# A change to a kernel

A Trainium2 kernel in raw Bass. Each change is traced through the code before it is run; then its result is given, and at the end why.

## The inputs

The reference program's inputs, by name, type and shape:

~~~text
L0_attn_a_x: float32 [2, 1024, 128]
L0_attn_a_time_maa_x: float32 [1, 1, 128]
L0_attn_a_time_maa_w: float32 [1, 1, 128]
L0_attn_a_time_maa_k: float32 [1, 1, 128]
L0_attn_a_time_maa_v: float32 [1, 1, 128]
L0_attn_a_time_maa_r: float32 [1, 1, 128]
L0_attn_a_maa_w1: float32 [128, 128]
L0_attn_a_maa_w2: float32 [4, 32, 128]
L0_attn_a_decay_w1: float32 [128, 64]
L0_attn_a_decay_w2: float32 [64, 128]
L0_attn_a_time_decay: float32 [1, 1, 128]
L0_attn_a_time_faaaa: float32 [1, 16, 1, 1, 8]
L0_attn_a_Wr: float32 [128, 128]
L0_attn_a_Wk: float32 [128, 128]
L0_attn_a_Wv: float32 [128, 128]
L0_attn_a_Wo: float32 [128, 128]
L0_attn_a_ln_g: float32 [128]
L0_attn_a_ln_b: float32 [128]
L0_attn_b_w_qkv: float32 [3072, 128]
L0_attn_b_w_out: float32 [128, 1024]
L0_attn_b_b_out: float32 [128]
L0_ffn_gate_w: float32 [128, 32]
L0_ffn_shared_gate_w: float32 [128, 256]
L0_ffn_shared_up_w: float32 [128, 256]
L0_ffn_shared_down_w: float32 [256, 128]
L0_ffn_routed_gate_w: float32 [32, 128, 256]
L0_ffn_routed_up_w: float32 [32, 128, 256]
L0_ffn_routed_down_w: float32 [32, 256, 128]
~~~

## The kernel

This version passes the check below. Parts that the changes do not touch are left out, as marked.

~~~python
from contextlib import ExitStack
import concourse.bass as bass
from concourse import mybir
F32 = mybir.dt.float32
BF16 = mybir.dt.bfloat16
I32 = mybir.dt.int32
U32 = mybir.dt.uint32
ALU = mybir.AluOpType
ACT = mybir.ActivationFunctionType
AX = mybir.AxisListType.X
P = 128
C = 128
BATCH = 2
SEQ = 1024
TOK = BATCH * SEQ
TILES = TOK // P
CHUNK = 512
CT = CHUNK // P
STEPS = TOK // CHUNK
HALVES = SEQ // CHUNK
EPS = 1e-5
ARENA = 24000
CREDIT = 1
HEADS_A = 16
N_A = C // HEADS_A
DECAY = 64
MIX = 32
HEADS_B = 16
D_B = 64
PAIRS = HEADS_B * D_B // P
LEVELS = 5
COARSE = sum(TOK // 2 ** (l + 1) for l in range(1, LEVELS + 1))
OCT = 1024
SUB = OCT // P
EXPERTS = 32
INNER = 256
WROW = 2 * INNER + INNER // P * C
SLOTS = 48
assert SLOTS >= TOK // P + EXPERTS - 1 and SLOTS % 4 == 0
CONST = {}
_at = 0
for _n, _w in [("ident", P), ("head_ones", P), ("later", P), ("expert_rank", EXPERTS),
               ("tile_reset", EXPERTS * TILES), ("slot_no", SLOTS), ("tile_start", TILES),
               ("mask_causal", 32), ("mask_block", 32), ("half", TILES), ("pick", N_A * P)]:
    CONST[_n] = (_at, _w)
    _at += _w
CONST_COLS = _at
class Chain:
    def __init__(self, eng, sem):
        self.eng, self.sem, self.n, self.moving = eng, sem, 0, 0
    def __call__(self, ins):
        ins.then_inc(self.sem, 1)
        self.n += 1
        self.eng.wait_ge(self.sem, self.moving + self.n)
    def enter(self, i, per):
        self.moving, self.start, self.per = i * per, self.n, per
    def leave(self, times):
        assert self.n - self.start == self.per, (self.n - self.start, self.per)
        self.moving, self.n = 0, self.start + self.per * times
def hybrid_block(nc, w, out):
    with ExitStack() as ctx:
        def sb(name, shape, dt=F32):
            return ctx.enter_context(nc.sbuf_tensor(name, shape, dt))
        def sem(name):
            return ctx.enter_context(nc.semaphore(name))
        psum = ctx.enter_context(nc.psum_tensor("psum", [P, 8 * 512], F32))
        bank = [psum[:, i * 512:i * 512 + 512] for i in range(8)]
# ... lines 68 to 80 left out
        def carve(n):
            at = used[0]
            used[0] += n
            assert used[0] <= ARENA, used[0]
            return arena[:, at:at + n]
        def constant(name):
            at, width = CONST[name]
            return const[:, at:at + width]
        ident = constant("ident")
        (maa_x, maa_w, maa_k, maa_v, maa_r, t_decay, faaaa, ln_g, ln_b) = (vectors[:, i:i + 1] for i in range(9))
        sorted_x = nc.dram_tensor("sorted_x", (SLOTS * P, C), F32, kind="Internal").ap()
        sorted_y = nc.dram_tensor("sorted_y", (SLOTS * P, C), F32, kind="Internal").ap()
# ... lines 93 to 97 left out
        def tiles_of(ap):
            return ap.rearrange("p (a b) -> p a b", b=C)
        def over(col):
            return col.unsqueeze(2).to_broadcast([P, CT, C])
        mean, var, rstd = (stat[:, CT * i:CT * i + CT] for i in range(3))
        def norm_first(dve, chain, src, centred, square):
            chain(dve.reduce_sum(mean, src, AX))
            chain(dve.scalar_tensor_tensor(tiles_of(centred), over(mean), -1.0 / C, src, ALU.mult, ALU.add))
            chain(dve.tensor_tensor(square, centred, centred, ALU.mult))
            chain(dve.reduce_sum(var, tiles_of(square), AX))
            dve.tensor_scalar(var, var, 1.0 / C, EPS, ALU.mult, ALU.add).then_inc(ln_var, 1)
        def norm_last(dve, centred, target, n):
            dve.wait_ge(ln_rstd, n + 1)
            return dve.tensor_tensor(tiles_of(target), tiles_of(centred), over(rstd), ALU.mult)
        def norm(dve, chain, src, centred, square, target, n, free):
            norm_first(dve, chain, src, centred, square)
            free()
            return norm_last(dve, centred, target, n)
        def norm_power(pool, n):
            pool.wait_ge(ln_var, n + 1)
            pool.tensor_tensor(rstd, var, constant("half")[:, 0:CT], ALU.pow).then_inc(ln_rstd, 1)
# ... lines 119 to 142 left out
        XT_BANK, MISC, FRONT, ROWED, YB, OB = bank[0], bank[1], bank[2:4], bank[4:6], bank[6], bank[7]
        credited = [s[n] for n in "diag kv xf tf o y_done yn_t yn_copied rkv g diag_in state xs d added".split()]
        def a_pe(pe):
            pe.wait_ge(s["weights"], 1)
            pe.wait_ge(loaded, LOADS * 16)
            pe.matmul(MISC[:, 0:1], constant("head_ones"), t_decay, start=True, stop=True).then_inc(s["decay_in"], 1)
            def turn_x(g, half):
                pe.wait_ge(s["xn"], 2 * (g - half) + half + 1)
                if half == 0:
                    pe.wait_ge(s["yn_copied"], g + CREDIT)
                else:
                    pe.wait_ge(s["xs"], g + CREDIT)
                for t in range(CT):
                    i = pe.transpose(XT_BANK[:, t * P:t * P + P], a_norm[2][:, t * C:t * C + C], ident)
                i.then_inc(s["xt"], 1)
            def mix_in(g, half):
                pe.wait_ge(s["xxx"], g + 1)
                pe.wait_ge(s["d"], g + CREDIT)
                pe.matmul(MISC[:, :], w1, a_xxx, start=True, stop=True).then_inc(s["mix_in"], 1)
            def mix_out(g, half, f):
                if f == 0:
                    pe.wait_ge(s["mix"], g + 1)
                if f < 2:
                    pe.wait_ge(s["rkv"], 3 * g + CREDIT)
                else:
                    pe.wait_ge(s["tf"], 4 * g + f - 1 + CREDIT)
                pe.matmul(FRONT[f % 2][:, :], w2[f * MIX:f * MIX + MIX, :], a_mix[f * MIX:f * MIX + MIX, :],
                          start=True, stop=True).then_inc(s["wf"], 1)
            def decay_hidden(g, half):
                pe.wait_ge(s["xf"], 4 * g + 1 + CREDIT)
                pe.matmul(MISC[0:DECAY, :], dw1, a_in[half][0], start=True, stop=True).then_inc(s["decay_in"], 1)
            def project(g, half, n):
                pe.wait_ge(s["xf"], 4 * g + n + 2 + CREDIT)
                if n == 0:
                    pe.wait_ge(s["tf"], 4 * g + 4 + CREDIT)
                if n == 2:
                    pe.wait_ge(s["rkv"], 3 * g + 1 + CREDIT)
                at = (1, 2, 0)[n]
                pe.matmul(FRONT[n % 2][:, :], wrkvo[:, at * C:at * C + C], a_in[half][n + 1],
                          start=True, stop=True).then_inc(s["proj"], 1)
            def decay_out(g, half):
                pe.wait_ge(s["th"], g + 1)
                pe.matmul(MISC[:, :], dw2_mean[0:DECAY, :], a_th[0:DECAY, :], start=True, stop=True)\
                  .then_inc(s["dlog"], 1)
# ... lines 187 to 203 left out
            def turn_y(g, half):
                pe.wait_ge(s["y"], g + 1)
                if half == 0:
                    pe.wait_ge(s["xs"], g + 2 + CREDIT)
                else:
                    pe.wait_ge(s["yn_copied"], g + CREDIT)
                for t in range(CT):
                    i = pe.transpose(XT_BANK[:, t * P:t * P + P], a_y[:, t * P:t * P + P], ident)
                i.then_inc(s["yt"], 1)
            def turn_back(g, half):
                pe.wait_ge(s["xn"], 2 * (g - half) + half + 3)
                for t in range(CT):
                    i = pe.transpose(XT_BANK[:, t * P:t * P + P], a_norm[2][:, t * C:t * C + C], ident)
                i.then_inc(s["yn_t"], 1)
            def project_y(g, half):
                pe.wait_ge(s["yn_copied"], g + 1 + CREDIT)
                pe.wait_ge(s["diag"], 2 - half + g + CREDIT)
                pe.wait_ge(s["added"], g + CREDIT)
                for t in range(CT):
                    i = pe.matmul(OB[:, t * C:t * C + C], a_ynt[:, t * P:t * P + P], wrkvo[:, 3 * C:4 * C],
                                  start=True, stop=True)
                i.then_inc(s["o"], 1)
# ... lines 226 to 266 left out
            def copy_x(g, half):
                act.wait_ge(s["xt"], g + 1)
                act.wait_ge(s["xf"], 4 * (g - half) + CREDIT)
                if half:
                    act.wait_ge(s["xs"], g + CREDIT)
                    act.activation(a_x[1][:, 0:1], a_x[0][:, CHUNK:CHUNK + 1], ACT.Copy)
                act.activation(a_x[half][:, 1:CHUNK + 1], XT_BANK[:, :], ACT.Copy).then_inc(s["xs"], 1)
            def mix(g, half):
                act.wait_ge(s["mix_in"], g + 1)
                act.activation(a_mix, MISC[:, :], ACT.Tanh).then_inc(s["mix"], 1)
# ... lines 277 to 285 left out
            def copy_diagonal(g, half):
                act.wait_ge(s["diag_in"], g + 1 + CREDIT)
                act.activation(a_diag, OB[:, :], ACT.Copy).then_inc(s["diag"], 1)
            def copy_y(g, half):
                act.wait_ge(s["yn_t"], g + 1 + CREDIT)
                act.wait_ge(s["o"], g + CREDIT)
                act.activation(a_ynt, XT_BANK[:, :], ACT.Identity, scale=ln_g, bias=ln_b)\
                   .then_inc(s["yn_copied"], 1)
# ... lines 294 to 308 left out
            def add_x(g, half, f):
                pool.wait_ge(s["tf"], 4 * g + f + 1 + CREDIT)
                x = a_in[half][f]
                pool.tensor_tensor(x, x, a_x[half][:, 1:CHUNK + 1], ALU.add).then_inc(s["xf"], 1)
# ... lines 313 to 354 left out
            def norm_x(g, half):
                def free():
                    if half == 0:
                        dve.wait_ge(s["yn_t"], g + CREDIT)
                    else:
                        dve.wait_ge(s["xt"], g)
                norm(dve, chain, tiles_of(x_tok[:, bass.ds(g * CHUNK, CHUNK)]), a_norm[0], a_norm[1], a_norm[2],
                     2 * (g - half) + half, free).then_inc(s["xn"], 1)
            def shift(g, half):
                dve.wait_ge(s["xs"], g + 1 + CREDIT)
                x = a_x[half][:, 1:CHUNK + 1]
                chain(dve.tensor_tensor(a_xx, a_x[half][:, 0:CHUNK], x, ALU.subtract))
                dve.scalar_tensor_tensor(a_xxx, a_xx, maa_x, x, ALU.mult, ALU.add).then_inc(s["xxx"], 1)
            def mix(g, half, f):
                dve.wait_ge(s["wf"], 4 * g + f + 1)
                dve.scalar_tensor_tensor(a_in[half][f], FRONT[f % 2][:, :], (maa_w, maa_k, maa_v, maa_r)[f], a_xx,
                                         ALU.add, ALU.mult).then_inc(s["tf"], 1)
            def first_states(g, half):
                dve.wait_ge(s["g"], N_A * g + CREDIT)
                if half == 0:
                    chain(dve.memset(a_state[:, :, 0], 0.0))
                else:
                    chain(dve.tensor_copy(a_state[:, :, 0], a_state[:, :, CHUNK]))
# ... lines 378 to 397 left out
            def outputs(g, half):
                dve.wait_ge(s["y_done"], N_A * g + N_A + CREDIT)
                dve.wait_ge(s["dv"], g + 1)
                dve.tensor_tensor(a_y, YB[:, :], a_diag, ALU.add).then_inc(s["y"], 1)
            def norm_y_first(g, half):
                dve.wait_ge(s["yt"], g + 1)
                norm_first(dve, chain, tiles_of(XT_BANK[:, :]), a_norm[0], a_norm[1])
            def norm_y_last(g, half):
                if half == 0:
                    dve.wait_ge(s["xt"], g + 2)
                else:
                    dve.wait_ge(s["yn_t"], g + CREDIT)
                norm_last(dve, a_norm[0], a_norm[2], 2 * (g - half) + half + 2).then_inc(s["xn"], 1)
            def add_output(g, half):
                dve.wait_ge(s["o"], g + 1 + CREDIT)
                chunk = x_tok[:, bass.ds(g * CHUNK, CHUNK)]
                dve.tensor_tensor(chunk, chunk, OB[:, :], ALU.add).then_inc(s["added"], 1)
# ... lines 415 to 469 left out
        LN_F, LN_B = [2 * STEPS, 4 * STEPS], 3 * STEPS
# ... lines 471 to 481 left out
            def step(c, stages):
                for stage, d in stages:
                    if not isinstance(c, int) or c + d >= 0:
                        stage(c + d)
# ... lines 486 to 496 left out
            def turn(c):
                g = c + STEPS * k
                pe.wait_ge(t["xn"], g + 1)
                pe.wait_ge(t["xt_copied"], g + CREDIT)
                for i in range(CT):
                    mm = pe.transpose(bank[0][:, i * P:i * P + P], f_norm[2][:, i * C:i * C + C], ident)
                mm.then_inc(t["xt"], 1)
# ... lines 504 to 512 left out
            def shared_in(c):
                g = c + STEPS * k
                pe.wait_ge(t["h"], 2 * g + CREDIT)
                for n in (0, 2, 1, 3):
                    pe.matmul(bank[2 + n][:, :], shared_up[:, n * P:n * P + P], f_xt_all[:, bass.ds(c * CHUNK, CHUNK)],
                              start=True, stop=True).then_inc(t["shared"], 1)
# ... lines 519 to 539 left out
            def find(stage):
                def load(s, j):
                    expert_at[stage] = pe.value_load(f_slot_at[0:1, bass.ds(s, 1)], min_val=0,
                                                     max_val=(EXPERTS - 1) * WROW)
                return load
            def turn_in(s, j):
                n = SLOTS * k + s
                pe.wait_ge(slot_in[j], 16 * (SLOTS // 4 * k + 1) + 4 * (s - j))
                pe.wait_ge(t["gxt"], n - 1 + CREDIT)
                pe.transpose(bank[j % 2][:, 0:P], f_gx[j], ident).then_inc(t["gx_t"], 1)
            def gate_up(s, j):
                n = SLOTS * k + s
                w_up = experts[:, bass.ds(expert_at["up"], 2 * INNER)]
                pe.wait_ge(t["gxt"], n + 1 + CREDIT)
                pe.wait_ge(t["sh"], n - 1 + CREDIT)
                pe.matmul(bank[2 + j % 2][:, :], f_gxt[j % 2], w_up, start=True, stop=True)\
                  .then_inc(t["gu"], 1)
            def turn_h(s, j):
                n = SLOTS * k + s
                pe.wait_ge(t["sh"], n + 1 + CREDIT)
                pe.wait_ge(t["sht"], n - 1 + CREDIT)
                for half in range(2):
                    mm = pe.transpose(bank[4 + j % 2][:, half * P:half * P + P], f_sh[j % 2][:, half * P:half * P + P], ident)
                mm.then_inc(t["sh_t"], 1)
# ... lines 564 to 574 left out
        def slots(eng, stages):
            lead = max(d for _, d in stages)
            lag = min(d for _, d in stages)
            first, last = 4, SLOTS - 4
            def step(s, j):
                for stage, d in stages:
                    if isinstance(s, int) and not 0 <= s + d < SLOTS:
                        continue
                    stage(s + d, (j + d) % 4)
            for s in range(-lead, first):
                step(s, s % 4)
            with eng.Fori(first // 4, last // 4) as i:
                for j in range(4):
                    step(i * 4 + j, j)
            for s in range(last, SLOTS - lag):
                step(s, s % 4)
        def f_act(act, k):
            def copy_x(c):
                g = c + STEPS * k
                act.wait_ge(t["xt"], g + 1 + CREDIT)
                if not isinstance(g, int) or g > 0:
                    act.wait_ge(t["logits"], g)
                act.activation(f_xt, bank[0][:, :], ACT.Copy)
                act.activation(f_xt_all[:, bass.ds(c * CHUNK, CHUNK)], bank[0][:, :], ACT.Copy).then_inc(t["xt_copied"], 1)
            def gate_shared(c):
                g = c + STEPS * k
                for n in range(2):
                    act.wait_ge(t["shared"], 4 * g + 2 * n + 1)
                    act.wait_ge(t["h"], 2 * g + CREDIT)
                    act.activation(f_gated[n], bank[2 + n][:, :], ACT.Silu).then_inc(t["gated"], 1)
# ... lines 605 to 608 left out
            def copy_in(s, j):
                n = SLOTS * k + s
                act.wait_ge(t["gx_t"], n + 1 + CREDIT)
                act.wait_ge(t["gu"], n - 1 + CREDIT)
                act.activation(f_gxt[j % 2], bank[j % 2][:, 0:P], ACT.Copy).then_inc(t["gxt"], 1)
            def gate(s, j):
                n = SLOTS * k + s
                act.wait_ge(t["gu"], n + 1 + CREDIT)
                act.wait_ge(t["sh"], n - 1 + CREDIT)
                act.activation(f_sg[j % 2], bank[2 + j % 2][:, 0:INNER], ACT.Silu).then_inc(t["sg"], 1)
            def copy_y(s, j):
                n = SLOTS * k + s
                act.wait_ge(t["y"], STEPS * (k + 1) + n + 1 + CREDIT)
                act.wait_ge(slot_out[j], 16 * (SLOTS // 4) * k + 4 * (s - j) + CREDIT)
                act.activation(f_gy[j], bank[6 + j % 2][:, 0:C], ACT.Copy).then_inc(t["y_copied"], 1)
            slots(act, [(copy_in, 1), (gate, 0), (copy_y, -2)])
        def f_dve(dve, chain, k):
            def norm_chunk(c):
                g = c + STEPS * k
                def free():
                    dve.wait_ge(t["xt"], g + CREDIT)
                    dve.wait_ge(t["xs"], g + CREDIT)
                chunk = x_tok[:, bass.ds(c * CHUNK, CHUNK)]
                norm(dve, chain, tiles_of(chunk), f_norm[0], f_norm[1], f_norm[2], c + LN_F[k], free).then_inc(t["xn"], 1)
            def route(c):
                g = c + STEPS * k
# ... lines 635 to 648 left out
            def product_shared(c):
                g = c + STEPS * k
                dve.wait_ge(t["y"], g + SLOTS * k + CREDIT)
                for n in range(2):
                    dve.wait_ge(t["shared"], 4 * g + 2 * n + 2)
                    dve.wait_ge(t["gated"], 2 * g + n + 1 + CREDIT)
                    dve.tensor_tensor(f_h[n], f_gated[n], bank[4 + n][:, :], ALU.mult).then_inc(t["h"], 1)
            def add_shared(c):
                g = c + STEPS * k
                chunk = x_tok[:, bass.ds(c * CHUNK, CHUNK)]
                dve.wait_ge(t["y"], g + SLOTS * k + 1 + CREDIT)
                dve.tensor_tensor(chunk, chunk, bank[6][:, :], ALU.add).then_inc(t["down"], 1)
# ... lines 661 to 687 left out
            def product(s, j):
                n = SLOTS * k + s
                dve.wait_ge(t["sg"], n + 1 + CREDIT)
                dve.wait_ge(t["sh_t"], n - 1 + CREDIT)
                dve.tensor_tensor(f_sh[j % 2], f_sg[j % 2], bank[2 + j % 2][:, INNER:2 * INNER], ALU.mult)\
                   .then_inc(t["sh"], 1)
            def copy_h(s, j):
                n = SLOTS * k + s
                dve.wait_ge(t["sh_t"], n + 1 + CREDIT)
                dve.wait_ge(t["y"], STEPS * (k + 1) + n - 1 + CREDIT)
                dve.tensor_copy(f_sht[j % 2], bank[4 + j % 2][:, 0:INNER]).then_inc(t["sht"], 1)
            slots(dve, [(copy_h, -1), (product, 0)])
            dve.wait_ge(t["down"], STEPS * (k + 1) + CREDIT)
        def add_experts(dve, k, c):
            dve.wait_ge(gathered[c], 16 * CT * (k + 1))
            part = slice(c * CHUNK, c * CHUNK + CHUNK)
            return dve.tensor_tensor(x_tok[:, part], x_tok[:, part], f_back[:, part], ALU.add)
        def f_pool(pool, k):
            def power(c):
                norm_power(pool, c + LN_F[k])
            def keep_x(c):
                pool.wait_ge(t["xn"], c + STEPS * k + 1)
                pool.tensor_copy(f_xs[:, bass.ds(c * CHUNK, CHUNK)], f_norm[2]).then_inc(t["xs"], 1)
            chunks(pool, [(power, 1), (keep_x, 1)])
            x3 = f_xs.rearrange("p (i c) -> p i c", c=C)
            pool.wait_ge(t["xs"], STEPS * (k + 1) + CREDIT)
            pool.wait_ge(t["scored"], k + 1 + CREDIT)
            pool.tensor_tensor(x3, x3, f_score.unsqueeze(2).to_broadcast([P, TILES, C]), ALU.mult).then_inc(t["scaled"], 1)
            pool.wait_ge(t["scaled"], k + 1)
            pool.wait_ge(t["placed"], k + 1)
# ... lines 718 to 723 left out
        def gather(pool, c):
            for i in range(c * CT, c * CT + CT):
                pool.indirect_dma_start(out=f_back[:, i * C:i * C + C], out_offset=None, in_=sorted_y,
                                        in_offset=bass.IndirectOffsetOnAxis(ap=f_row[:, i:i + 1], axis=0))\
                    .then_inc(gathered[c], 16)
        def f_sp(sp, k):
            sp.wait_ge(scattered, 16 * TILES * (k + 1))
            def fetch(s, j):
                n = SLOTS * k + s
                if not isinstance(n, int) or n >= 4:
                    sp.wait_ge(t["gx_t"], n - 3 + CREDIT)
                sp.dma_start(f_gx[j], sorted_x[bass.ds(s * P, P), :]).then_inc(slot_in[j], 16)
            def store(s, j):
                sp.wait_ge(t["y_copied"], SLOTS * k + s + 1 + CREDIT)
                sp.dma_start(sorted_y[bass.ds(s * P, P), :], f_gy[j]).then_inc(slot_out[j], 16)
            slots(sp, [(fetch, 3), (store, -3)])
        used[0] = 0
        b_x = carve(TOK)
        b_odd, b_even = carve(OCT), carve(OCT)
        b_q, b_k = carve(OCT), carve(OCT)
        b_v = [carve(SUB * 3 * D_B).rearrange("p (i c) -> p i c", c=3 * D_B) for _ in range(2)]
        b_s, b_st = carve(2 * SUB * 32), carve(2 * SUB * 32)
        b_max = carve(2 * SUB)
        b_wide = [carve(2 * SUB * P).rearrange("p (s q) -> p s q", q=P) for _ in range(2)]
        b_yt = carve(TOK)
        pools_at = used[0]
        b_at = carve(TOK)
        b_yc, b_ac = carve(OCT), carve(OCT)
        b_yn = carve(TOK)
        b_w, b_w_next = carve(3 * P), carve(3 * P)
        b_wo = carve(C)
        b_bias = carve(C)
        b_norm = [b_q[:, 0:CHUNK], b_q[:, CHUNK:OCT], b_k[:, 0:CHUNK]]
        b_pool, at = [b_x], pools_at
        for level in range(1, LEVELS + 1):
            b_pool.append(arena[:, at:at + TOK // 2 ** level])
            at += TOK // 2 ** level
        FIRST_OF = [sum(TOK // 2 ** (l + 1) for l in range(1, level)) for level in range(1, LEVELS + 2)]
        h = {n: sem("b_" + n) for n in (
            "xn xt x pooled packed ready w_copied proj q_out s_done masked st expd av y_out a_out summed divided normed o acc").split()}
        w_in, wo_in, bias_in = sem("b_w_in"), sem("b_wo_in"), sem("b_bias_in")
        credited += [h[n] for n in "xt x q_out s_done masked expd av y_out a_out summed divided normed o acc".split()]
        def attention(eng, order, chain=None, per=0):
            lead, lag = max(d for _, d in order), min(d for _, d in order)
            def step(p, k):
                for stage, d in order:
                    u = 3 * p + k + d
                    if isinstance(u, int) and not 0 <= u < 3 * PAIRS:
                        continue
                    stage(p + (k + d) // 3, (k + d) % 3, u, (k + d) % 2)
            for k in range(-lead, 6):
                step(0, k)
            with eng.Fori(1, PAIRS // 2 - 1) as i:
                if chain:
                    chain.enter(i - 1, per)
                for k in range(6):
                    step(2 * i, k)
            if chain:
                chain.leave(PAIRS // 2 - 2)
            for k in range(6 - lag):
                step(PAIRS - 2, k)
        def by_head(name, head):
            rows = slice(0, D_B) if (name == "y") == (head == 0) else slice(D_B, P)
            return psum[rows, (4 + 2 * head) * 512:(6 + 2 * head) * 512]
        def outputs_used(eng, p, o):
            if isinstance(p, int) and p == 0:
                return
            eng.wait_ge(h["normed"], (2 * p + o - 1 if o < 2 else 2 * p) + CREDIT)
        def b_columns(o, odd):
            return b_x[:, o * OCT:o * OCT + OCT] if o < 2 else (b_odd if odd else b_even)
        def b_pe(pe):
            with pe.Fori(0, STEPS) as c:
                pe.wait_ge(h["xn"], c + 1)
                pe.wait_ge(h["x"], c + CREDIT)
                for i in range(CT):
                    mm = pe.transpose(bank[0][:, i * P:i * P + P], b_norm[2][:, i * C:i * C + C], ident)
                mm.then_inc(h["xt"], 1)
            pe.wait_ge(h["x"], STEPS + CREDIT)
            pe.wait_ge(h["packed"], 1)
            pe.wait_ge(h["ready"], 1)
            def project_qk(p, o, u, r):
                if o == 0:
                    pe.wait_ge(h["w_copied"], p + 1)
                if o == 1 and (not isinstance(p, int) or p >= 2):
                    pe.wait_ge(h["acc"], 4 * (p - 1) + CREDIT)
                for n in range(4):
                    if not isinstance(u, int) or u > 0 or n > 0:
                        pe.wait_ge(h["q_out"], 6 * u + n - 1 + CREDIT)
                    pe.matmul(bank[n % 2][:, :], b_w[:, n // 2 * P:n // 2 * P + P],
                              b_columns(o, n < 2)[:, n % 2 * 512:n % 2 * 512 + 512],
                              start=True, stop=True).then_inc(h["proj"], 1)
            def project_v(p, o, u, r):
                for i in range(SUB):
                    if i % 4 == 0:
                        pe.wait_ge(h["q_out"], 6 * u + 3 + i // 4 + CREDIT)
                    if i == 5:
                        pe.wait_ge(h["masked"], u + CREDIT)
                    mm = pe.matmul(bank[i // 4][:, i % 4 * P:i % 4 * P + P], b_columns(o, False)[:, i * P:i * P + P],
                                   b_w[:, 2 * P:3 * P], start=True, stop=True)
                    if i % 4 == 3:
                        mm.then_inc(h["proj"], 1)
            def scores(p, o, u, r):
                for i in range(SUB):
                    for half in range(2):
                        for head in range(2):
                            rows = slice(head * D_B, head * D_B + D_B)
                            tok = slice(i * P + 64 * half, i * P + 64 * half + 64)
                            mm = pe.matmul(bank[2 + head][64 * half:64 * half + 64, i * 64:i * 64 + 64],
                                           b_q[rows, tok], b_k[rows, tok], start=True, stop=True)
                mm.then_inc(h["s_done"], 1)
            def weighted(p, o, u, r):
                pe.wait_ge(h["expd"], u + 1 + CREDIT)
                pe.wait_ge(h["q_out"], 6 * u + 6 + CREDIT)
                pe.wait_ge(h["y_out"], 2 * u + CREDIT)
                pe.wait_ge(h["a_out"], 2 * u + CREDIT)
                for head in range(2):
                    for i in range(SUB):
                        mm = pe.matmul(bank[4 + 2 * head + i // 4][:, i % 4 * P:i % 4 * P + P],
                                       b_v[r][:, i, head * D_B:head * D_B + P], b_wide[r][:, head * SUB + i, :],
                                       start=True, stop=True)
                mm.then_inc(h["av"], 1)
            def project_out(p, o, u, r):
                if o != 2:
                    return
                pe.wait_ge(h["normed"], 2 * p + 2 + CREDIT)
                pe.wait_ge(wo_in, 16 * p + 16)
                last = isinstance(u, int) and u + 4 >= 3 * PAIRS
                pe.wait_ge(h["q_out"], (18 * PAIRS if last else 6 * (u + 4) + 6) + CREDIT)
                for i in range(TILES):
                    if i % 4 == 0 and i >= 8:
                        pe.wait_ge(h["acc"], 4 * p + i // 4 - 1 + CREDIT)
                    mm = pe.matmul(bank[i // 4 % 2][:, i % 4 * C:i % 4 * C + C], b_yn[:, i * P:i * P + P], b_wo,
                                   start=True, stop=True)
                    if i % 4 == 3:
                        mm.then_inc(h["o"], 1)
            attention(pe, [(project_qk, 1), (project_v, 1), (scores, 1), (project_out, -3), (weighted, 0)])
        def b_act(act):
            with act.Fori(0, STEPS) as c:
                act.wait_ge(h["xt"], c + 1 + CREDIT)
                act.activation(b_x[:, bass.ds(c * CHUNK, CHUNK)], bank[0][:, :], ACT.Copy).then_inc(h["x"], 1)
            for level in range(1, LEVELS + 1):
                act.wait_ge(h["pooled"], level)
                n = TOK // 2 ** (level + 1)
                blocks = b_pool[level].rearrange("p (g two i) -> p g two i", two=2, i=16)
                for side, dst, scale in ((0, b_even, 1.0), (1, b_odd, 0.25 ** level)):
                    i = act.activation(dst[:, FIRST_OF[level - 1]:FIRST_OF[level - 1] + n]
                                       .rearrange("p (g i) -> p g i", i=16), blocks[:, :, side, :], ACT.Copy, scale=scale)
            i.then_inc(h["packed"], 1)
            act.wait_ge(h["ready"], 1)
            def copy_weights(p):
                act.wait_ge(w_in, 16 * p + 16)
                act.activation(b_w, b_w_next, ACT.Copy).then_inc(h["w_copied"], 1)
            def copy_bank(u, n):
                act.wait_ge(h["proj"], 6 * u + n + 1)
                dst = (b_q, b_k)[n // 2][:, n % 2 * 512:n % 2 * 512 + 512]
                act.activation(dst, bank[n % 2][:, :], ACT.Copy, scale=(D_B ** -0.5, 1.0)[n // 2]).then_inc(h["q_out"], 1)
            def copy_q(p, o, u, r):
                act.wait_ge(h["s_done"], u + CREDIT)
                for n in range(2):
                    copy_bank(u, n)
            def copy_k(p, o, u, r):
                for n in range(2, 4):
                    copy_bank(u, n)
            def copy_v(p, o, u, r):
                act.wait_ge(h["av"], (max(u - 1, 0) if isinstance(u, int) else u - 1) + CREDIT)
                heads = b_v[r].rearrange("p i (a d) -> p i a d", d=D_B)[:, :, 0:3:2, :]
                for n in range(2):
                    act.wait_ge(h["proj"], 6 * u + 5 + n)
                    act.activation(heads[:, 4 * n:4 * n + 4],
                                   bank[n][:, :].rearrange("p (i a d) -> p i a d", a=2, d=D_B), ACT.Copy)\
                       .then_inc(h["q_out"], 1)
                if o == 2 and not (isinstance(u, int) and u == 3 * PAIRS - 1):
                    copy_weights(p + 1)
            def exponents(p, o, u, r):
                act.wait_ge(h["st"], u + 1)
                act.wait_ge(h["av"], (max(u - 1, 0) if isinstance(u, int) else u - 1) + CREDIT)
                for j in range(4):
                    q = slice(32 * j, 32 * j + 32)
                    i = act.activation(b_wide[r][q, :, q], b_st[q, :].rearrange("p (s q) -> p s q", q=32), ACT.Exp)
                i.then_inc(h["expd"], 1)
            def copy_y(p, o, u, r):
                act.wait_ge(h["av"], u + 1 + CREDIT)
                outputs_used(act, p, o)
                dst = b_yt[:, o * OCT:o * OCT + OCT] if o < 2 else b_yc
                for head in range(2):
                    act.activation(dst[head * D_B:head * D_B + D_B, :], by_head("y", head), ACT.Copy).then_inc(h["y_out"], 1)
            copy_weights(0)
            attention(act, [(copy_q, 1), (copy_k, 1), (copy_y, -1), (exponents, 0), (copy_v, 1)])
        def b_dve(dve, chain):
            for c in range(STEPS):
                chain(add_experts(dve, 0, c))
                norm(dve, chain, tiles_of(x_tok[:, c * CHUNK:c * CHUNK + CHUNK]), *b_norm, c + LN_B,
                     lambda: dve.wait_ge(h["xt"], c + CREDIT)).then_inc(h["xn"], 1)
            dve.wait_ge(h["x"], STEPS + CREDIT)
            chain(dve.memset(b_odd[:, COARSE:OCT], 0.0))
            chain(dve.memset(b_even[:, COARSE:OCT], 0.0))
            for level in range(1, LEVELS + 1):
                two = b_pool[level - 1].rearrange("p (n two) -> p n two", two=2)
                dve.tensor_tensor(b_pool[level], two[:, :, 0], two[:, :, 1], ALU.add).then_inc(h["pooled"], 1)
                dve.wait_ge(h["pooled"], level)
            dve.wait_ge(bias_in, 16)
            x3 = x_tok[:, :].rearrange("p (i c) -> p i c", c=C)
            chain(dve.tensor_tensor(x3, x3, b_bias.unsqueeze(1).to_broadcast([P, TILES, C]), ALU.add))
            dve.wait_ge(h["packed"], 1)
            def soften(p, o, u, r):
                mask = constant("mask_causal" if o < 2 else "mask_block")
                s3 = b_s.rearrange("p (s k) -> p s k", k=32)
                dve.wait_ge(h["s_done"], u + 1 + CREDIT)
                if not isinstance(u, int) or u > 0:
                    dve.wait_ge(h["st"], u)
                for j in range(4):
                    rows = slice(32 * j, 32 * j + 32)
                    blocks = psum[rows, 2 * 512:4 * 512].rearrange("p (s k) -> p s k", k=64)[:, :, j % 2 * 32:j % 2 * 32 + 32]
                    i = dve.tensor_tensor(s3[rows], blocks, mask[rows].unsqueeze(1).to_broadcast([32, 2 * SUB, 32]), ALU.add)
                i.then_inc(h["masked"], 1)
                dve.wait_ge(h["masked"], u + 1 + CREDIT)
                chain(dve.reduce_max(b_max, s3, AX))
                chain(dve.tensor_tensor(s3, s3, b_max.unsqueeze(2).to_broadcast([P, 2 * SUB, 32]), ALU.subtract))
                dve.wait_ge(h["expd"], u + CREDIT)
                dve.transpose(b_st, b_s).then_inc(h["st"], 1)
            def copy_sums(p, o, u, r):
                dve.wait_ge(h["av"], u + 1 + CREDIT)
                outputs_used(dve, p, o)
                dst = b_at[:, o * OCT:o * OCT + OCT] if o < 2 else b_ac
                for head in range(2):
                    if o < 2:
                        i = dve.tensor_scalar(dst[head * D_B:head * D_B + D_B, :], by_head("a", head), 1e-8, None, ALU.add)
                    else:
                        i = dve.tensor_copy(dst[head * D_B:head * D_B + D_B, :], by_head("a", head))
                    i.then_inc(h["a_out"], 1)
            def divide(batch):
                def stage(p, o, u, r):
                    if o == 2:
                        if batch == 0:
                            dve.wait_ge(h["summed"], p + 1 + CREDIT)
                        part = b_at[:, batch * OCT:batch * OCT + OCT]
                        dve.reciprocal(part, part).then_inc(h["divided"], 1)
                return stage
            def gather_out(p, o, u, r):
                if o != 2:
                    return
                for n in range(4):
                    dve.wait_ge(h["o"], 4 * p + n + 1 + CREDIT)
                    part = slice(n * 512, n * 512 + 512)
                    dve.tensor_tensor(x_tok[:, part], x_tok[:, part], bank[n % 2][:, :], ALU.add).then_inc(h["acc"], 1)
            attention(dve, [(divide(0), -1), (divide(1), -2), (soften, 1), (gather_out, -3), (copy_sums, 0)], chain, 6 * 2)
            dve.wait_ge(h["acc"], 4 * PAIRS + CREDIT)
        def b_pool_engine(pool):
            gather(pool, 0)
            for c in range(STEPS):
                if c + 1 < STEPS:
                    gather(pool, c + 1)
                norm_power(pool, c + LN_B)
            for r in range(2):
                pool.memset(b_wide[r], 0.0)
                i = pool.memset(b_v[r][:, :, D_B:2 * D_B], 1.0)
            i.then_inc(h["ready"], 1)
            chain = Chain(pool, pool_chain)
            def join(p, o, u, r):
                if o != 2:
                    return
                for sums in (True, False):
                    pool.wait_ge(h["a_out" if sums else "y_out"], 2 * u + 2 + CREDIT)
                    fine, coarse = (b_at, b_ac) if sums else (b_yt, b_yc)
                    for level in range(1, LEVELS + 1):
                        span = 2 ** level
                        at, count = FIRST_OF[level - 1], TOK // (2 * span)
                        dst = fine.rearrange("p (g c s) -> p g c s", c=32, s=span)[:, :, 16:32, span - 1]
                        i = pool.tensor_tensor(dst, dst, coarse[:, at:at + count].rearrange("p (g c) -> p g c", c=16), ALU.add)
                        if sums and level == LEVELS:
                            i.then_inc(h["summed"], 1)
                        else:
                            chain(i)
            def scale(p, o, u, r):
                if o != 2:
                    return
                pool.wait_ge(h["o"], 4 * p + CREDIT)
                for b in range(BATCH):
                    part = slice(b * OCT, b * OCT + OCT)
                    pool.wait_ge(h["divided"], 2 * p + b + 1 + CREDIT)
                    pool.tensor_tensor(b_yn[:, part], b_yt[:, part], b_at[:, part], ALU.mult).then_inc(h["normed"], 1)
            attention(pool, [(join, 0), (scale, 0)], chain, 2 * (2 * LEVELS - 1))
        def b_sp(sp):
            def weights_in(p):
                sp.dma_start(b_w_next.rearrange("p (n c) -> p n c", c=P), w["w_qkv"][bass.ds(p, 1)].rearrange("a c n j -> (a c) n j"))\
                  .then_inc(w_in, 16)
            def out_weights_in(p):
                sp.dma_start(b_wo, w["w_out"][bass.ds(p, 1)].rearrange("a c j -> (a c) j")).then_inc(wo_in, 16)
            sp.wait_ge(h["xn"], 1)
            sp.dma_start(b_bias, w["b_out"].to_broadcast([P, C])).then_inc(bias_in, 16)
            weights_in(0)
            out_weights_in(0)
            sp.wait_ge(h["w_copied"], 1)
            weights_in(1)
            with sp.Fori(2, PAIRS) as p:
                sp.wait_ge(h["w_copied"], p)
                weights_in(p)
                sp.wait_ge(h["o"], 4 * (p - 1) + CREDIT)
                out_weights_in(p - 1)
            sp.wait_ge(h["o"], 4 * (PAIRS - 1) + CREDIT)
            out_weights_in(PAIRS - 1)
        final = sem("final")
# ... lines 1026 to 1032 left out
        LOADS, LATER_LOADS = len(loads), len(later)
        EXPERT_LOADS = 8
        @block.sync
        def _(sp):
# ... lines 1037 to 1039 left out
            for dst, src in loads:
                sp.dma_start(dst, src).then_inc(loaded, 16)
            for dst, src in later:
                sp.dma_start(dst, src).then_inc(loaded_later, 16)
            for i in range(EXPERT_LOADS):
                part = slice(i * EXPERTS * WROW // EXPERT_LOADS, (i + 1) * EXPERTS * WROW // EXPERT_LOADS)
                sp.dma_start(experts[:, part], w["experts"][:, part]).then_inc(loaded_experts, 16)
            sp.wait_ge(zero_row, 1)
            sp.dma_start(sorted_x.rearrange("(s p) c -> p s c", p=P), zeros[:, :].unsqueeze(1).to_broadcast([P, SLOTS, C]))\
# ... lines 1049 to 1058 left out
        def _(pe):
            a_pe(pe)
            f_pe(pe, 0)
            b_pe(pe)
            f_pe(pe, 1)
        @block.scalar
        def _(act):
            a_act(act)
            f_act(act, 0)
            b_act(act)
            f_act(act, 1)
# ... lines 1070 to 1082 left out
        def _(dve):
            chain = a_dve(dve)
            f_dve(dve, chain, 0)
            b_dve(dve, chain)
            f_dve(dve, chain, 1)
            for c in range(STEPS):
                add_experts(dve, 1, c).then_inc(final, 1)
# ... lines 1090 to 1092 left out
    def put(name, value):
        at, width = CONST[name]
        c[:, at:at + width] = np.broadcast_to(value, (P, width))
# ... lines 1096 to 1112 left out
def kernel(**inputs):
# ... lines 1114 to 1143 left out
    for name, v in laid.items():
        v = np.ascontiguousarray(v)
        arrays["in_" + name] = v
        aps[name] = nc.dram_tensor("in_" + name, v.shape, mybir.dt.from_np(v.dtype), kind="ExternalInput").ap()
    out = nc.dram_tensor("out_0", (TILES, P, C), F32, kind="ExternalOutput").ap()
# ... lines 1149 to 1152 left out
~~~

## The check

Each version is built for the chip and then run in the instruction-level simulator with its race detector on. The run must end, and the outputs must be finite and agree with the reference within bounds. A version can fail by a data race, a semaphore race, a deadlock, NaN or inf, wrong values, a read of memory that it has not written, or a refusal by the build. The simulator fills memory that was never written with NaN and refuses most reads of bytes that still belong to an earlier tile. The race detector takes semaphore waits and drains, with what follows from them, as order. Queue order serves between TensorE's matmuls and transposes, except in the row-tile case below; on another engine it does not order a compute instruction's write after an earlier compute instruction's read, whatever the distance. It also counts as data races, when nothing orders them, two engines on one PSUM bank and 32-partition quadrant, reads included; two matmuls from different row tiles of one tiling mode into one bank and quadrant; and two Pool instructions in which different Q7 cores both read or both write the same 16 partitions, the cores being counted from each operand's start partition. A wait on an engine's compute instruction covers its earlier compute instructions. Most reads of SBUF or PSUM bytes last written under another tensor's name are refused, padding included.

## Change 1, to the kernel above

~~~diff
--- before.py
+++ after.py
@@ -3,6 +3,7 @@
 from concourse import mybir
 F32 = mybir.dt.float32
 BF16 = mybir.dt.bfloat16
+F16 = mybir.dt.float16
 I32 = mybir.dt.int32
 U32 = mybir.dt.uint32
 ALU = mybir.AluOpType
@@ -35,6 +36,7 @@
 EXPERTS = 32
 INNER = 256
 WROW = 2 * INNER + INNER // P * C
+LIFT = 64.0
 SLOTS = 48
 assert SLOTS >= TOK // P + EXPERTS - 1 and SLOTS % 4 == 0
 CONST = {}
@@ -738,8 +740,12 @@
                 sp.dma_start(sorted_y[bass.ds(s * P, P), :], f_gy[j]).then_inc(slot_out[j], 16)
             slots(sp, [(fetch, 3), (store, -3)])
         used[0] = 0
-        b_x = carve(TOK)
-        b_odd, b_even = carve(OCT), carve(OCT)
+        def halves(a):
+            both = a.bitcast(F16)
+            n = both.shape[-1] // 2
+            return both[:, 0:n], both[:, n:2 * n]
+        b_x = halves(carve(TOK))
+        b_coarse = halves(carve(2 * OCT))
         b_q, b_k = carve(OCT), carve(OCT)
         b_v = [carve(SUB * 3 * D_B).rearrange("p (i c) -> p i c", c=3 * D_B) for _ in range(2)]
         b_s, b_st = carve(2 * SUB * 32), carve(2 * SUB * 32)
@@ -750,17 +756,19 @@
         b_at = carve(TOK)
         b_yc, b_ac = carve(OCT), carve(OCT)
         b_yn = carve(TOK)
-        b_w, b_w_next = carve(3 * P), carve(3 * P)
+        b_w, b_w_next = [halves(carve(3 * P)) for _ in range(2)], carve(3 * P)
+        x_full, coarse_full = b_yn, b_yt
+        odd_full, even_full = coarse_full[:, 0:OCT], coarse_full[:, OCT:2 * OCT]
         b_wo = carve(C)
         b_bias = carve(C)
         b_norm = [b_q[:, 0:CHUNK], b_q[:, CHUNK:OCT], b_k[:, 0:CHUNK]]
-        b_pool, at = [b_x], pools_at
+        b_pool, at = [x_full], pools_at
         for level in range(1, LEVELS + 1):
             b_pool.append(arena[:, at:at + TOK // 2 ** level])
             at += TOK // 2 ** level
         FIRST_OF = [sum(TOK // 2 ** (l + 1) for l in range(1, level)) for level in range(1, LEVELS + 2)]
         h = {n: sem("b_" + n) for n in (
-            "xn xt x pooled packed ready w_copied proj q_out s_done masked st expd av y_out a_out summed divided normed o acc").split()}
+            "xn xt x x_low pooled packed high split ready w_high w_split proj q_out s_done masked st expd av y_out a_out summed divided normed o acc").split()}
         w_in, wo_in, bias_in = sem("b_w_in"), sem("b_wo_in"), sem("b_bias_in")
         credited += [h[n] for n in "xt x q_out s_done masked expd av y_out a_out summed divided normed o acc".split()]
         def attention(eng, order, chain=None, per=0):
@@ -789,8 +797,11 @@
             if isinstance(p, int) and p == 0:
                 return
             eng.wait_ge(h["normed"], (2 * p + o - 1 if o < 2 else 2 * p) + CREDIT)
-        def b_columns(o, odd):
-            return b_x[:, o * OCT:o * OCT + OCT] if o < 2 else (b_odd if odd else b_even)
+        PARTS = ((0, 0), (1, 0), (0, 1))
+        def b_columns(o, odd, part):
+            if o < 2:
+                return b_x[part][:, o * OCT:o * OCT + OCT]
+            return b_coarse[part][:, 0:OCT] if odd else b_coarse[part][:, OCT:2 * OCT]
         def b_pe(pe):
             with pe.Fori(0, STEPS) as c:
                 pe.wait_ge(h["xn"], c + 1)
@@ -799,27 +810,33 @@
                     mm = pe.transpose(bank[0][:, i * P:i * P + P], b_norm[2][:, i * C:i * C + C], ident)
                 mm.then_inc(h["xt"], 1)
             pe.wait_ge(h["x"], STEPS + CREDIT)
-            pe.wait_ge(h["packed"], 1)
+            pe.wait_ge(h["x_low"], STEPS)
             pe.wait_ge(h["ready"], 1)
             def project_qk(p, o, u, r):
                 if o == 0:
-                    pe.wait_ge(h["w_copied"], p + 1)
+                    pe.wait_ge(h["w_split"], p + 1)
+                if isinstance(u, int) and u == 2:
+                    pe.wait_ge(h["split"], 1)
                 if o == 1 and (not isinstance(p, int) or p >= 2):
                     pe.wait_ge(h["acc"], 4 * (p - 1) + CREDIT)
                 for n in range(4):
                     if not isinstance(u, int) or u > 0 or n > 0:
                         pe.wait_ge(h["q_out"], 6 * u + n - 1 + CREDIT)
-                    pe.matmul(bank[n % 2][:, :], b_w[:, n // 2 * P:n // 2 * P + P],
-                              b_columns(o, n < 2)[:, n % 2 * 512:n % 2 * 512 + 512],
-                              start=True, stop=True).then_inc(h["proj"], 1)
+                    for i, (a, b) in enumerate(PARTS):
+                        mm = pe.matmul(bank[n % 2][:, :], b_w[(r + o) % 2][a][:, n // 2 * P:n // 2 * P + P],
+                                       b_columns(o, n < 2, b)[:, n % 2 * 512:n % 2 * 512 + 512],
+                                       start=(i == 0), stop=(i == 2))
+                    mm.then_inc(h["proj"], 1)
             def project_v(p, o, u, r):
                 for i in range(SUB):
                     if i % 4 == 0:
                         pe.wait_ge(h["q_out"], 6 * u + 3 + i // 4 + CREDIT)
                     if i == 5:
                         pe.wait_ge(h["masked"], u + CREDIT)
-                    mm = pe.matmul(bank[i // 4][:, i % 4 * P:i % 4 * P + P], b_columns(o, False)[:, i * P:i * P + P],
-                                   b_w[:, 2 * P:3 * P], start=True, stop=True)
+                    for n, (a, b) in enumerate(PARTS):
+                        mm = pe.matmul(bank[i // 4][:, i % 4 * P:i % 4 * P + P],
+                                       b_columns(o, False, b)[:, i * P:i * P + P],
+                                       b_w[(r + o) % 2][a][:, 2 * P:3 * P], start=(n == 0), stop=(n == 2))
                     if i % 4 == 3:
                         mm.then_inc(h["proj"], 1)
             def scores(p, o, u, r):
@@ -860,40 +877,43 @@
         def b_act(act):
             with act.Fori(0, STEPS) as c:
                 act.wait_ge(h["xt"], c + 1 + CREDIT)
-                act.activation(b_x[:, bass.ds(c * CHUNK, CHUNK)], bank[0][:, :], ACT.Copy).then_inc(h["x"], 1)
+                act.activation(x_full[:, bass.ds(c * CHUNK, CHUNK)], bank[0][:, :], ACT.Copy)
+                act.activation(b_x[0][:, bass.ds(c * CHUNK, CHUNK)], bank[0][:, :], ACT.Copy).then_inc(h["x"], 1)
             for level in range(1, LEVELS + 1):
-                act.wait_ge(h["pooled"], level)
+                act.wait_ge(h["pooled"], level + 1)
                 n = TOK // 2 ** (level + 1)
                 blocks = b_pool[level].rearrange("p (g two i) -> p g two i", two=2, i=16)
-                for side, dst, scale in ((0, b_even, 1.0), (1, b_odd, 0.25 ** level)):
+                for side, dst, scale in ((0, even_full, 1.0), (1, odd_full, LIFT * 0.25 ** level)):
                     i = act.activation(dst[:, FIRST_OF[level - 1]:FIRST_OF[level - 1] + n]
                                        .rearrange("p (g i) -> p g i", i=16), blocks[:, :, side, :], ACT.Copy, scale=scale)
             i.then_inc(h["packed"], 1)
+            act.wait_ge(h["packed"], 1)
+            act.activation(b_coarse[0], coarse_full, ACT.Copy).then_inc(h["high"], 1)
             act.wait_ge(h["ready"], 1)
-            def copy_weights(p):
+            def high_weights(p, parity):
                 act.wait_ge(w_in, 16 * p + 16)
-                act.activation(b_w, b_w_next, ACT.Copy).then_inc(h["w_copied"], 1)
-            def copy_bank(u, n):
+                act.activation(b_w[parity][0], b_w_next, ACT.Copy, scale=LIFT).then_inc(h["w_high"], 1)
+            def copy_bank(u, n, scale):
                 act.wait_ge(h["proj"], 6 * u + n + 1)
                 dst = (b_q, b_k)[n // 2][:, n % 2 * 512:n % 2 * 512 + 512]
-                act.activation(dst, bank[n % 2][:, :], ACT.Copy, scale=(D_B ** -0.5, 1.0)[n // 2]).then_inc(h["q_out"], 1)
+                act.activation(dst, bank[n % 2][:, :], ACT.Copy, scale=scale).then_inc(h["q_out"], 1)
             def copy_q(p, o, u, r):
                 act.wait_ge(h["s_done"], u + CREDIT)
                 for n in range(2):
-                    copy_bank(u, n)
+                    copy_bank(u, n, D_B ** -0.5 / (LIFT if o < 2 else LIFT * LIFT))
             def copy_k(p, o, u, r):
                 for n in range(2, 4):
-                    copy_bank(u, n)
+                    copy_bank(u, n, 1 / LIFT)
             def copy_v(p, o, u, r):
                 act.wait_ge(h["av"], (max(u - 1, 0) if isinstance(u, int) else u - 1) + CREDIT)
                 heads = b_v[r].rearrange("p i (a d) -> p i a d", d=D_B)[:, :, 0:3:2, :]
                 for n in range(2):
                     act.wait_ge(h["proj"], 6 * u + 5 + n)
                     act.activation(heads[:, 4 * n:4 * n + 4],
-                                   bank[n][:, :].rearrange("p (i a d) -> p i a d", a=2, d=D_B), ACT.Copy)\
-                       .then_inc(h["q_out"], 1)
-                if o == 2 and not (isinstance(u, int) and u == 3 * PAIRS - 1):
-                    copy_weights(p + 1)
+                                   bank[n][:, :].rearrange("p (i a d) -> p i a d", a=2, d=D_B), ACT.Copy,
+                                   scale=1 / LIFT).then_inc(h["q_out"], 1)
+                if o == 0 and not (isinstance(p, int) and p == PAIRS - 1):
+                    high_weights(p + 1, (r + 1) % 2)
             def exponents(p, o, u, r):
                 act.wait_ge(h["st"], u + 1)
                 act.wait_ge(h["av"], (max(u - 1, 0) if isinstance(u, int) else u - 1) + CREDIT)
@@ -907,7 +927,8 @@
                 dst = b_yt[:, o * OCT:o * OCT + OCT] if o < 2 else b_yc
                 for head in range(2):
                     act.activation(dst[head * D_B:head * D_B + D_B, :], by_head("y", head), ACT.Copy).then_inc(h["y_out"], 1)
-            copy_weights(0)
+            act.wait_ge(h["split"], 1)
+            high_weights(0, 0)
             attention(act, [(copy_q, 1), (copy_k, 1), (copy_y, -1), (exponents, 0), (copy_v, 1)])
         def b_dve(dve, chain):
             for c in range(STEPS):
@@ -915,16 +936,25 @@
                 norm(dve, chain, tiles_of(x_tok[:, c * CHUNK:c * CHUNK + CHUNK]), *b_norm, c + LN_B,
                      lambda: dve.wait_ge(h["xt"], c + CREDIT)).then_inc(h["xn"], 1)
             dve.wait_ge(h["x"], STEPS + CREDIT)
-            chain(dve.memset(b_odd[:, COARSE:OCT], 0.0))
-            chain(dve.memset(b_even[:, COARSE:OCT], 0.0))
+            chain(dve.memset(odd_full[:, COARSE:OCT], 0.0))
+            dve.memset(even_full[:, COARSE:OCT], 0.0).then_inc(h["pooled"], 1)
             for level in range(1, LEVELS + 1):
                 two = b_pool[level - 1].rearrange("p (n two) -> p n two", two=2)
                 dve.tensor_tensor(b_pool[level], two[:, :, 0], two[:, :, 1], ALU.add).then_inc(h["pooled"], 1)
-                dve.wait_ge(h["pooled"], level)
+                dve.wait_ge(h["pooled"], level + 1)
             dve.wait_ge(bias_in, 16)
             x3 = x_tok[:, :].rearrange("p (i c) -> p i c", c=C)
             chain(dve.tensor_tensor(x3, x3, b_bias.unsqueeze(1).to_broadcast([P, TILES, C]), ALU.add))
-            dve.wait_ge(h["packed"], 1)
+            dve.wait_ge(h["high"], 1)
+            dve.tensor_tensor(b_coarse[1], coarse_full, b_coarse[0], ALU.subtract).then_inc(h["split"], 1)
+            def low_weights(p, parity):
+                dve.wait_ge(h["w_high"], p + 1)
+                dve.scalar_tensor_tensor(b_w[parity][1], b_w_next, LIFT, b_w[parity][0], ALU.mult, ALU.subtract)\
+                   .then_inc(h["w_split"], 1)
+            low_weights(0, 0)
+            def next_weights(p, o, u, r):
+                if o == 0 and not (isinstance(p, int) and p == PAIRS - 1):
+                    low_weights(p + 1, (r + 1) % 2)
             def soften(p, o, u, r):
                 mask = constant("mask_causal" if o < 2 else "mask_block")
                 s3 = b_s.rearrange("p (s k) -> p s k", k=32)
@@ -966,14 +996,21 @@
                     dve.wait_ge(h["o"], 4 * p + n + 1 + CREDIT)
                     part = slice(n * 512, n * 512 + 512)
                     dve.tensor_tensor(x_tok[:, part], x_tok[:, part], bank[n % 2][:, :], ALU.add).then_inc(h["acc"], 1)
-            attention(dve, [(divide(0), -1), (divide(1), -2), (soften, 1), (gather_out, -3), (copy_sums, 0)], chain, 6 * 2)
+            attention(dve, [(divide(0), -1), (divide(1), -2), (soften, 1), (next_weights, 1), (gather_out, -3), (copy_sums, 0)], chain, 6 * 2)
             dve.wait_ge(h["acc"], 4 * PAIRS + CREDIT)
         def b_pool_engine(pool):
+            def low_x(c):
+                pool.wait_ge(h["x"], c + 1 + CREDIT)
+                part = slice(c * CHUNK, c * CHUNK + CHUNK)
+                pool.tensor_tensor(b_x[1][:, part], x_full[:, part], b_x[0][:, part], ALU.subtract).then_inc(h["x_low"], 1)
             gather(pool, 0)
             for c in range(STEPS):
                 if c + 1 < STEPS:
                     gather(pool, c + 1)
                 norm_power(pool, c + LN_B)
+                if c > 0:
+                    low_x(c - 1)
+            low_x(STEPS - 1)
             for r in range(2):
                 pool.memset(b_wide[r], 0.0)
                 i = pool.memset(b_v[r][:, :, D_B:2 * D_B], 1.0)
@@ -1013,10 +1050,10 @@
             sp.dma_start(b_bias, w["b_out"].to_broadcast([P, C])).then_inc(bias_in, 16)
             weights_in(0)
             out_weights_in(0)
-            sp.wait_ge(h["w_copied"], 1)
+            sp.wait_ge(h["w_split"], 1)
             weights_in(1)
             with sp.Fori(2, PAIRS) as p:
-                sp.wait_ge(h["w_copied"], p)
+                sp.wait_ge(h["w_split"], p)
                 weights_in(p)
                 sp.wait_ge(h["o"], 4 * (p - 1) + CREDIT)
                 out_weights_in(p - 1)
~~~

### Trace

1. The hunks in order.
- F16 and `LIFT = 64.0` are added.
- `b_x`, `b_coarse` and two `b_w` become fp16 high/low halves of arena columns. `x_full` aliases `b_yn`, and `coarse_full` aliases `b_yt`.
- Semaphores `x_low`, `high`, `split`, `w_high`, `w_split` replace `w_copied`.
- PE: each projection becomes three fp16 matmuls into banks 0/1. It waits on `x_low`, on `split` at u = 2, and on `w_split`.
- ScalarE: writes `x_full` and `b_x[0]`, packs into `coarse_full`, writes `b_coarse[0]`, rescales its copies. `high_weights(p + 1)` runs at o = 0 instead of o = 2.
- VectorE: the memsets count in `pooled`. It writes `b_coarse[1]`. `low_weights` is added, called from `next_weights` at offset +1.
- Pool: `low_x` writes `b_x[1]`.
- SP: waits on `w_split` before refilling `b_w_next`.

2. Arena space, in fp32 columns. `b_x` 2048, coarse 2048, q/k 2048, `b_v` 3072, s/st 1024, max 16, wide 4096, `b_yt` 2048 give 16400. `b_at` 2048, yc/ac 2048, `b_yn` 2048 give 22544. Two `b_w` 768, `b_w_next` 384, `b_wo` and `b_bias` 256 give 23952, below 24000. The assert in `carve` holds.

3. Shapes. `halves(carve(TOK))` gives 4096 fp16 columns, two of 2048. `b_coarse` gives two of 2048, odd first, matching `odd_full = coarse_full[:, 0:OCT]`. `b_w` gives two of 384, which covers `2 * P:3 * P`. The matmul operands are both fp16 in SBUF with fp32 output in PSUM, legal for TensorE. The flags start on part 0 and stop on part 2, with no other group opened in between in that bank.

4. Scales. The weights carry 64. Coarse q also carries 64 from the odd side, and `copy_q` divides by LIFT * LIFT at o = 2. k and v use the even side and divide by LIFT. The values balance. The dropped low-times-low term is about 2^-22 relative. No value fault is seen.

5. Is `coarse_full` ready and free? The even memset raises `pooled` to 1 and level 1 raises it to 2. ScalarE waits `level + 1` = 2 before its first pack, so both memsets are behind it. `packed` precedes the high copy, `high` precedes VectorE's subtract, and ScalarE waits `split` before attention, so `copy_y` into `b_yt` comes afterwards. Closed by `act.wait_ge(h["split"], 1)`.

6. Are `x_full` and `b_x[1]` ordered? `low_x(c)` waits `x >= c + 1 + CREDIT`, and the increment sits on the later of the two activations. PE waits `x_low >= STEPS`. Pool's later `scale` write to `b_yn` waits on `divided`, which is downstream of PE's projections. Whether `f_back` overlaps `x_full` while gathers are in flight depends on the f-phase layout, whose lines are left out. This stays unresolved.

7. Weight parity. Bases in `attention` are even, so (r + o) % 2 equals pair % 2: for k + d = 6, o = 0, r = 0, pair = base + 2, parity 0. `high_weights(p + 1)` writes the buffer of pair p - 1. At that point ScalarE has waited `proj >= 6 * u + 6` with u = 3p, so PE has finished reading that pair. There is no overwrite race.

8. Can the weight supply stall? The first trips:
- ScalarE calls `high_weights(0)` before attention. At u = 0 (step -1) it calls `high_weights(1)`, waiting w_in >= 32. SP issues `weights_in(1)` after `w_split >= 1`, which `low_weights(0, 0)` gives. That runs.
- At u = 3 (step 2) it calls `high_weights(2)`, waiting w_in >= 48. SP's loop at p = 2 waits `w_split >= 2`, given by `low_weights(1)`, and issues `weights_in(2)`. That runs.
- SP, still in p = 2, then waits `h["o"] >= 4 * (2 - 1) + CREDIT` = 5. Only after this come `out_weights_in(1)` and, in trip p = 3, `weights_in(3)`.

9. The next trip, step k = 5 of the prologue. ScalarE's `copy_v` has u = 6, o = 0, p = 2. It finishes both `q_out` increments and then calls `high_weights(3, 1)`, waiting w_in >= 64. Only three weight DMAs have been issued, so `w_in` reaches 48. The fourth needs SP past o >= 5.

10. Who raises `o` to 5? It starts at CREDIT = 1. `project_out` has offset -3, so at k = 5 it has u = 2, o = 2, p = 0. Its `q_out` wait is 6 * 6 + 6 + 1 = 43, which u = 6's copies satisfy. Groups i = 0..3 and 4..7 raise `o` to 3. At i = 8 it waits `h["acc"] >= 4 * 0 + 2 - 1 + 1` = 2. `acc` starts at 1 and rises only in VectorE's `gather_out`.

11. Can VectorE reach `gather_out` for pair 0? Its order is `(soften, 1), (next_weights, 1), (gather_out, -3)`. At k = 5, `gather_out` has u = 2, its first o = 2 call. Ahead of it in the same step, `next_weights` has u = 6, o = 0, p = 2, which is not PAIRS - 1, so `low_weights(3, 1)` runs `dve.wait_ge(h["w_high"], 4)`. `w_high` has come from pairs 0, 1 and 2 only, value 3, and it is not in `credited`. The fourth increment is the activation ScalarE holds back in step 9.

12. The cycle: VectorE waits `w_high` 4 from ScalarE. ScalarE waits `w_in` 64 from SP. SP waits `o` 5 from PE. PE waits `acc` 2 from VectorE's `gather_out`, which stands behind the first wait. Does another route exist? Pool's `scale` only supplies `normed`, and `join` supplies `summed`; neither raises any of these four. The old code did the weight copy at o = 2 on ScalarE alone, so VectorE went on to `gather_out`. No line opens the cycle.

13. Other places. `next_weights` adds no chained instruction, so `leave` still sees 12 per trip. `split` is awaited by PE at the integer u = 2, before the first coarse read. The refill of `b_w_next` waits `w_split`, which follows both of its readers.

14. Weighing. The four-engine wait cycle at step 5 is met on every schedule, since all its counts are fixed. The possible `x_full`/`f_back` overlap cannot be judged from the printed lines and ranks below it. The forecast is a hang in attention, during pair 0's output projection.

Verdict before the run: it deadlocks (chance of passing: 4 in 100).

### Result

The version deadlocked.

~~~text
DeadlockException: Deadlock detected!
simulate(): machine quiescent with 53 timeline(s) still parked — deadlock:
  core 0 I-2088: parked on SemWait { wait: SyncWait { sync_type: semaphore, id: 206, ant_name: Some("b_acc"), wait_mode: sem_ge_imm, wait_value: Some(2), wait_reg: None }, receive_overhead_ns: 29 }
  core 0 I-4707: parked on SemWait { wait: SyncWait { sync_type: semaphore, id: 207, ant_name: Some("b_w_in"), wait_mode: sem_ge_imm, wait_value: Some(64), wait_reg: None }, receive_overhead_ns: 8 }
  core 0 I-5690: parked on SemWait { wait: SyncWait { sync_type: semaphore, id: 201, ant_name: Some("b_a_out"), wait_mode: sem_ge_imm, wait_value: Some(13), wait_reg: None }, receive_overhead_ns: 35 }
[cut]
~~~

## Trying a fix

Step 12 found this cycle: `b_acc` 2 is PE's `project_out`, `b_w_in` 64 is ScalarE's `high_weights(3, 1)`, and `b_a_out` 13 is Pool's downstream `join`. The message is cut before further parks. `gather_out` must precede `next_weights`; both halves of the early weight split then stay.

~~~diff
--- before.py
+++ after.py
@@ -997,5 +997,5 @@
                     part = slice(n * 512, n * 512 + 512)
                     dve.tensor_tensor(x_tok[:, part], x_tok[:, part], bank[n % 2][:, :], ALU.add).then_inc(h["acc"], 1)
-            attention(dve, [(divide(0), -1), (divide(1), -2), (soften, 1), (next_weights, 1), (gather_out, -3), (copy_sums, 0)], chain, 6 * 2)
+            attention(dve, [(divide(0), -1), (divide(1), -2), (soften, 1), (gather_out, -3), (next_weights, 1), (copy_sums, 0)], chain, 6 * 2)
             dve.wait_ge(h["acc"], 4 * PAIRS + CREDIT)
         def b_pool_engine(pool):
~~~

At k = 5 ScalarE has already raised `q_out` to 43, so PE and `gather_out` can finish pair 0. Then `o` reaches 5, SP fetches weights 3, and `w_high` reaches 4. Later pairs repeat this, and the chain count stays 12. The left-out arena layout may still hide an overlap between `f_back` and `x_full`; that is the main remaining risk. Chance of passing: 84 in 100.

The patched version passed the check.

The run confirms that placing `gather_out` ahead of `next_weights` removes the cycle, and it meets no race between `f_back` and `x_full`; the patched version was not run on a chip. The patch cures the fault and keeps both weight halves at o = 0. It gives up starting `low_weights` before `gather_out` in the same step, so the split for pair p + 1, called from `next_weights` at pair p, now follows pair p - 2's output sums. The VectorE order is not the only place where the cycle can be opened, as the "must" of the try suggests: in `b_sp` the refill of `b_w_next` needs only `w_split`, and it stands behind the wait on `o` only by program order. Issuing `weights_in(3)` before the wait for `o` 5 would open it as well (not run).

## Why change 1 failed

The deciding rule comes from the code: each engine meets its waits in program order, with fixed counts. A wait on a refill must not stand ahead of the work that the refill's own gate needs.

Before the change, `copy_weights(3)` came at u = 8, step 7, two steps after pair 0's `gather_out`, and VectorE took no part in the weight copy.

A chip would hang too (not run); the Trainium skill's page "Debugging Trainium Hangs" names unsatisfiable semaphore waits as a cause.

The trace in hindsight. The forecast was right. Steps 9 to 12 decided it, and their counts hold against the message. No deciding step needs correction. Step 6 left the place of `f_back` against `x_full` open, because it rests on left-out lines. The patched version keeps that layout unchanged and meets no race there, which settles the doubt for the checker. The arena sum of 23952 in step 2 also recounts.

To carry over. When a prefetch that waits on a refill is moved to an earlier stage and given a second engine's half, take the first trip that needs a refill gated by downstream output. List what stands behind the new wait on each in-order engine, and check whether that gate depends on any of it.
